# A change to a kernel

A Trainium2 kernel in raw Bass. Each change is traced through the code before it is run; then its result is given, and at the end why.

## The inputs

From the reference program:

~~~python
kernel_name = 'mk_macaron_d2_jaxref_r8_67fc8e'
~~~

The reference program's inputs, by name, type and shape:

~~~text
L0_attn_x: float32 [4, 1024, 128]
L0_attn_W_k: float32 [128, 128]
L0_attn_W_v: float32 [128, 128]
L0_attn_W_o: float32 [128, 128]
L0_ffn_w1: float32 [128, 512]
L0_ffn_b1: float32 [512]
L0_ffn_w2: float32 [512, 128]
L0_ffn_b2: float32 [128]
L1_attn_ln_gamma: float32 [128]
L1_attn_ln_beta: float32 [128]
L1_attn_w_qkv: float32 [3072, 128]
L1_attn_w_out: float32 [128, 1024]
L1_attn_b_out: float32 [128]
L1_ffn_wqkv: float32 [2, 128, 1536]
L1_ffn_q_scale: float32 [2, 64]
L1_ffn_k_scale: float32 [2, 64]
L1_ffn_wo: float32 [2, 512, 128]
L1_ffn_ln_g: float32 [2, 128]
L1_ffn_ln_b: float32 [2, 128]
L1_ffn_w1: float32 [2, 128, 682]
L1_ffn_b1: float32 [2, 682]
L1_ffn_w2: float32 [2, 341, 128]
L1_ffn_b2: float32 [2, 128]
~~~

## The kernel

This version passes the check below. Parts that the changes do not touch are left out, as marked.

~~~python
from contextlib import ExitStack
import concourse.bass as bass
from concourse import mybir
import numpy as np
F32 = mybir.dt.float32
F32R = mybir.dt.float32r
BF16 = mybir.dt.bfloat16
ALU = mybir.AluOpType
ACT = mybir.ActivationFunctionType
AX = mybir.AxisListType
P = 128
B, S = 4, 1024
TPB = S // P
NT = B * TPB
EPS = 1e-5
BIG = -1e30
class Ctx:
    pass
def semaphores(nc, stack, first=100):
    made = []
    def sem(name):
        made.append(stack.enter_context(nc.semaphore(name, num=first + len(made))))
        return made[-1]
# ... lines 24 to 28 left out
        sem, clear = semaphores(nc, st, first=200)
# ... lines 30 to 63 left out
def gelu_ffn(nc, c, w1_d, b1_d, w2_d, b2_d):
# ... lines 65 to 69 left out
    with ExitStack() as st:
        def sb(name, shape, dt=F32):
            return st.enter_context(nc.sbuf_tensor(c.fresh(name), shape, dt))
# ... lines 73 to 81 left out
        sem, clear = semaphores(nc, st)
# ... lines 83 to 100 left out
        with nc.Block() as block:
            @block.gpsimd
            def _(pool):
# ... lines 104 to 106 left out
                bias = half_b2[:].rearrange("p (g e) -> p g e", g=1).broadcast_to([P, G, P])
# ... lines 108 to 111 left out
            def _(dve):
# ... lines 113 to 118 left out
                def sums(i):
                    dve.wait_ge(down_ready, i + 1)
                    dve.wait_ge(x_b2_ready, i + 1)
                    dve.scalar_tensor_tensor(c.X[:, bass.ds(i * G, G), :].rearrange("p g e -> p (g e)"), down[:, 0, :], 0.5,
                                             x_b2[:].rearrange("p g e -> p (g e)"),
                                             ALU.mult, ALU.add).then_inc(x_ready, 1)
                dve.sem_inc(x_ready, 1)
# ... lines 126 to 136 left out
            def _(pe):
                pe.wait_ge(weights, 64)
                def turn(i):
                    pe.wait_ge(xn_ready, i * G + G)
                    for j in range(G):
                        m = pe.transpose(tr[:, 0, j * P:(j + 1) * P], xn[:, j, :], c.ident[:])
                    m.then_inc(tr_ready, 1)
# ... lines 144 to 165 left out
            def _(act):
                act.wait_ge(weights, 64)
                act.sem_inc(hid_ready, CH)
                act.preload_act_table(ACT.Gelu)
                with act.Fori(0, STEPS) as i:
                    for k in range(CH):
                        up = (up0, up1)[k // 2]
                        act.wait_ge(up_ready, i * CH + k + 1)
# ... lines 174 to 230 stand in the diff
                    sp.dma_start(wk[:], wk_d).then_inc(loaded, 16)
# ... lines 232 to 251 stand in the diff
                        for t in range(TPB):
                            m = pe.matmul(c.slots[0][:, t // 4, (t % 4) * P:(t % 4 + 1) * P],
# ... lines 254 to 260 stand in the diff
                        m.then_inc(qT_ready, 1)
# ... lines 262 to 275 stand in the diff
                    dve.wait_ge(loaded, 80)
                    dve.scalar_tensor_tensor(merged[:], c.slots[2][:, 0, 0:P], SCALE, block_mask[:], ALU.mult, ALU.mult)\
# ... lines 278 to 447 stand in the diff
            turned = sem("turned")
            cT_ready = sem("cT_ready")
            y_ready = sem("y_ready")
            x_ready = sem("x_ready")
            cT = [oT[:, 512 * k:512 * k + 512] for k in range(2)]
            G = 4
            with nc.Block() as block:
# ... lines 455 to 472 left out
                def _(act):
                    for i in range(NT // G):
# ... lines 475 to 477 left out
                        act.activation(cT[i % 2], c.slots[i % 2][:, 0, :], ACT.Copy).then_inc(cT_ready, 1)
                @block.vector
                def _(dve):
                    for i in range(NT // G):
                        xs = c.X[:, i * G:(i + 1) * G, :].rearrange("p t d -> p (t d)")
                        dve.wait_ge(y_ready, i + 1)
                        dve.tensor_tensor(xs, c.slots[2 + i % 2][:, 0, :], xs, ALU.add).then_inc(x_ready, 1)
            clear()
def local_layers(nc, c, d):
    HEADS, D, WIN = 8, 64, 64
    PAIRS = HEADS // 2
    LONE = 4
# ... lines 490 to 494 left out
    JOBS = ["next t1", "tq0", "tq1", "tq2", "tq3", "s0", "s1", "s2", "s3", "next qk0", "pt0", "pt1", "pt2", "pt3",
            "o0", "o1", "o2", "o3", "t2", "next v0", "next qk1", "hc", "next v1", "next qk2", "t3", "next v2",
            "next qk3", "up0", "next v3", "up1", "up2", "down"]
    flat = "p a n -> p (a n)"
# ... lines 499 to 501 left out
        return c.slots[JOBS.index(job if job in JOBS else "next " + job) % 4]
    with ExitStack() as st:
        def sb(name, shape, dt=F32):
            return st.enter_context(nc.sbuf_tensor(c.fresh(name), shape, dt))
# ... lines 506 to 515 left out
        centre = sb("centre", [P, P])
# ... lines 517 to 520 left out
        sq = [sb(f"sq{k}", [P, 1024]) for k in range(2)]
# ... lines 522 to 550 left out
        with ExitStack() as st2:
            sem, clear = semaphores(nc, st2)
            h_ready = sem("h_ready")
            loaded = sem("loaded")
# ... lines 555 to 576 left out
        sem, clear = semaphores(nc, st)
        w_qk_loaded = sem("w_qk_loaded")
        w_loaded = sem("w_loaded")
# ... lines 580 to 587 left out
        sq_ready = sem("sq_ready")
# ... lines 589 to 591 left out
        v_ready = sem("v_ready")
        v_out = sem("v_out")
        v_carried = sem("v_carried")
        norm_ready = sem("norm_ready")
# ... lines 596 to 601 left out
        s_ready = sem("s_ready")
# ... lines 603 to 610 left out
        o_ready = sem("o_ready")
# ... lines 612 to 695 left out
                    def values(u, j):
                        if u is FIRST and j >= 2:
                            pe.wait_ge(turn_ready, 3 * (j - 2) + 3)
                        pe.matmul(slot(f"v{j}")[:, 0, :], hT[:, j * P:(j + 1) * P], w_v[:], start=True, stop=True)\
                            .then_inc(v_ready, 1)
# ... lines 701 to 833 left out
                    def values(u, j):
                        if j == 0:
                            act.activation(v_mix[64:P, 0, :], v_mix[64:P, G, :], ACT.Copy).then_inc(v_carried, 1)
                        act.wait_ge(v_ready, G * u + j + 1)
                        own = slot(f"v{j}")[:, 0, :]
                        act.activation(v_mix[0:64, j, :], own[0:64, :], ACT.Copy).then_inc(v_out, 1)
                        if j == G - 1:
                            act.wait_ge(v_carried, u + 1)
                        act.activation(v_mix[64:P, j + 1, :], own[64:P, :], ACT.Copy).then_inc(v_out, 1)
                        act.activation(v[:, j, :], own, ACT.Copy).then_inc(v_out, 1)
                    def norms(u):
                        act.wait_ge(norm2_ready, G * u + G + 2)
                        act.activation(norm[:], norm2[:], ACT.Sqrt).then_inc(norm_ready, 1)
# ... lines 847 to 1049 left out
def normalised_columns(nc, c, dst, gain=None, shift=None, twice=False, loaded=None):
# ... lines 1051 to 1055 left out
        sem, clear = semaphores(nc, st)
# ... lines 1057 to 1089 left out
def causal_attention(nc, c, gain_d, shift_d, w_d, wo_d, bias_d):
    HEADS, D = 16, 64
    PAIRS = HEADS // 2
    UNITS = B * PAIRS
    JOBS = 2 * TPB
    WIDE = JOBS // 2
    USES = JOBS - WIDE // 2
    RING = 8
    T_LAG, PV_LAG = 3, 7
    AHEAD = PV_LAG + 1
    PROJECT = {8: (0,), 9: (1,), 10: (2,), 11: (3,), 12: (4,), 13: (5,)}
    PARTS = (0, 2, 4, 8, 12)
    HALF = S // 2
    flat = "p a n -> p (a n)"
# ... lines 1104 to 1106 left out
        unit, n = n // JOBS, n % JOBS
        return unit * USES + (n if n < WIDE else WIDE + (n - WIDE) // 2)
    with ExitStack() as st:
        def sb(name, shape, dt=F32):
            return st.enter_context(nc.sbuf_tensor(c.fresh(name), shape, dt))
        gain = sb("gain", [P, 1])
        shift = sb("shift", [P, 1])
        bias = sb("bias", [P, P])
        xT = sb("xT", [P, NT * P])
        w = sb("w_qkv", [P, 3, P])
        wo = sb("w_out", [P, P])
# ... lines 1118 to 1126 left out
        inv = sb("inv", [P, JOBS])
        oT = sb("oT", [P, S])
        turn = c.slots[2]
# ... lines 1130 to 1132 left out
            loaded = sem("loaded")
# ... lines 1134 to 1141 left out
        sem, clear = semaphores(nc, st)
        w_loaded = sem("w_loaded")
        wo_loaded = sem("wo_loaded")
        x_ready = sem("x_ready")
        p_ready = sem("p_ready")
        hi_ready = sem("hi_ready")
        lo_ready = sem("lo_ready")
        xv_ready = sem("xv_ready")
        v_ready = sem("v_ready")
        s_ready = sem("s_ready")
        max_ready = sem("max_ready")
        e_ready = sem("e_ready")
        inv_ready = sem("inv_ready")
# ... lines 1155 to 1158 left out
        o_ready = sem("o_ready")
        oT_ready = sem("oT_ready")
# ... lines 1161 to 1164 left out
        with nc.Block() as block:
# ... lines 1166 to 1174 left out
            def _(pe):
# ... lines 1176 to 1192 left out
                def scores(u, n, k, first=False):
                    i, h = tile_of(n), n % 2
                    if n % JOBS < 2:
                        unit = u + n // JOBS
                        pe.wait_ge(lo_ready, PARTS[4] * (unit + 1))
                        pe.wait_ge(v_ready, 2 * unit + h + 1)
                    if not (first and n < 2):
                        pe.wait_ge(e_ready, JOBS * u + n - 1)
                    qi = q[k][h][:, i * P:(i + 1) * P]
                    for bank in range(i // 4 + 1):
                        lo, hi = bank * 512, min((i + 1) * P, bank * 512 + 512)
                        out = c.slots[h][:, bank, 0:hi - lo]
                        pe.matmul(out, qi, k_hi[k][h][:, lo:hi], start=True, stop=False)
                        if bank == i // 4:
                            pe.matmul(c.slots[h][:, bank, hi - lo - P:hi - lo], c.ident_bf[:], c.causal[:],
                                      start=False, stop=False, skip_group_check=True)
                        m = pe.matmul(out, qi, k_lo[k][h][:, lo:hi], start=False, stop=True)
                    m.then_inc(s_ready, 1)
                def transpose(u, n, first=False):
                    r = n % RING
                    pe.wait_ge((scaled_dve, scaled_act)[n % 2], TPB * u + n // 2 + 1)
                    for bank, at, tiles in pieces(n):
                        if not (first and bank_uses(n) == 0):
                            pe.wait_ge(eT_out[bank], USES * u + bank_uses(n))
                        for t in range(tiles):
                            m = pe.transpose(turn[:, bank, t * P:(t + 1) * P], e[r][:, (at + t) * P:(at + t + 1) * P], c.ident[:])
                        m.then_inc(turned[bank], 1)
                def values(u, n, k):
                    i = tile_of(n)
                    if n == 1:
                        pe.wait_ge(x_ready, u + 1)
                    for bank in range(2):
                        pe.wait_ge(eT_out[bank], USES * u + bank_uses(n) + 1)
                    for t in range(i + 1):
                        for h in range(2):
                            m = pe.matmul(o[64 * h:64 * h + 64, i // 4, (i % 4) * P:(i % 4 + 1) * P],
                                          v[k][:, t, 64 * h:64 * h + 64], eT[(n - 1 + h) % RING][:, t * P:(t + 1) * P],
                                          start=(t == 0), stop=(t == i), skip_group_check=True)
                    if i == 0:
                        m.then_inc(o_ready, 1)
# ... lines 1233 to 1259 left out
            def _(dve):
                def low_part(u, m, k):
                    cols = slice(m % 2 * HALF, (m % 2 + 1) * HALF)
                    dve.wait_ge(hi_ready, PARTS[4] * u + PARTS[m + 1])
                    for h in range(2):
                        rows, others = slice(64 * h, 64 * h + 64), slice(64 - 64 * h, P - 64 * h)
# ... lines 1266 to 1273 left out
                def tick(u, n, k):
# ... lines 1275 to 1280 left out
                    last = n - 1
# ... lines 1282 to 1284 left out
                    if last >= 0:
# ... lines 1286 to 1288 left out
                        if last % 2 == 0:
                            dve.wait_ge(inv_ready, JOBS * u + last + 1)
                            part = e[last % RING][:, 0:(tile_of(last) + 1) * P]
# ... lines 1292 to 1315 left out
            def _(act):
                def project_out(u, m, k):
                    cols = slice(m % 2 * HALF, (m % 2 + 1) * HALF)
                    act.wait_ge(p_ready, 6 * u + m + 1)
                    if m >= 4:
                        act.activation(v[k][:, 4 * (m - 4):4 * (m - 3), :].rearrange("p t d -> p (t d)"), c.slots[m % 2][:, 1, :],
                                       ACT.Copy).then_inc(v_ready, 1)
                        return
                    for h in range(2):
                        rows, others = slice(64 * h, 64 * h + 64), slice(64 - 64 * h, P - 64 * h)
                        slot = c.slots[m % 2][rows, 1, :]
                        if m < 2:
                            act.activation(q[k][h][rows, cols], slot, ACT.Copy, scale=D ** -0.5).then_inc(hi_ready, 1)
                        else:
                            for out in (rows, others):
                                act.activation(k_hi[k][h][out, cols], slot, ACT.Copy).then_inc(hi_ready, 1)
                def tick(u, n, k):
                    i, h, col = tile_of(n), n % 2, n % JOBS
                    last = n - 1
# ... lines 1335 to 1339 left out
                    act.activation(e[n % RING][:, 0:(i + 1) * P], c.slots[h][:].rearrange(flat)[:, 0:(i + 1) * P], ACT.Exp,
                                   bias=nmax[:, col:col + 1], accum_out=total[:, col:col + 1]).then_inc(e_ready, 1)
                    if last > 0 and last % 2 == 1:
                        col = last % JOBS
                        act.wait_ge(inv_ready, JOBS * u + last + 1)
                        part = e[last % RING][:, 0:(tile_of(last) + 1) * P]
                        act.activation(part, part, ACT.Copy, scale=inv[:, col:col + 1]).then_inc(scaled_act, 1)
                def evacuate(u, n):
                    for bank, at, tiles in pieces(n):
                        if bank == 1:
                            act.wait_ge(turned[1], USES * u + bank_uses(n) + 1)
                            act.activation(eT[n % RING][:, at * P:(at + tiles) * P], turn[:, 1, 0:tiles * P],
                                           ACT.Copy).then_inc(eT_out[1], 1)
# ... lines 1353 to 1362 left out
            def _(pool):
                wide = bias[:].rearrange("p (t d) -> p t d", t=1).broadcast_to([P, NT, P])
                pool.tensor_tensor(c.X[:], c.X[:], wide, ALU.add).then_inc(x_ready, 1)
                with pool.Fori(0, UNITS) as u:
                    pool.wait_ge(p_ready, 6 * u + 6)
                    pool.tensor_copy(xv[:], xT[:, bass.ds((((u + 1) % UNITS) // PAIRS) * S, S)]).then_inc(xv_ready, 1)
        clear()
# ... lines 1370 to 1384 stand in the diff
    t = np.arange(S, dtype=np.float32)
    freqs = (t[:, None] * inv_freq[None, :]).astype(np.float64)
    growth = ((half + 0.4 * D) / (1.4 * D)).astype(np.float64)[None, :] ** ((t - S // 2) / (WIN // 2)).astype(np.float64)[:, None]
    both = [np.stack([8 * f * growth, f / growth], axis=1) for f in (np.cos(freqs), np.sin(freqs))]
    angles = np.stack([np.concatenate([both[0], both[0]], axis=2), np.concatenate([-both[1], both[1]], axis=2)], axis=1)
    angles = angles.astype(np.float32).reshape(TPB, P, 2, 2, D).transpose(1, 0, 2, 3, 4)
    r, k = np.arange(P)[:, None] % WIN, np.arange(2 * WIN)[None, :]
    second = np.arange(P)[:, None] >= WIN
    place = np.where(second, k, (k + WIN) % (2 * WIN))
    inside = (place >= r) & (place <= r + WIN)
    first = inside & (second | (place >= WIN))
# ... lines 1396 to 1405 stand in the diff
        sem, clear = semaphores(nc, st)
        loaded = sem("loaded")
        constants_ready = sem("constants_ready")
        with nc.Block() as block:
            @block.sync
            def _(sp):
                sp.dma_start(c.X[:], x_d.rearrange("(t p) d -> p t d", p=P)).then_inc(loaded, 16)
                sp.dma_start(c.ident[:], c.const["ident"]).then_inc(loaded, 16)
                sp.dma_start(future[:], c.const["causal"]).then_inc(loaded, 16)
            @block.vector
            def _(dve):
                dve.memset(c.eps[:], EPS).then_inc(constants_ready, 1)
                dve.wait_ge(loaded, 48)
                dve.tensor_copy(c.ident_bf[:], c.ident[:]).then_inc(constants_ready, 1)
                dve.tensor_copy(c.causal[:], future[:]).then_inc(constants_ready, 1)
        clear()
def store_x(nc, c, out_d):
    with ExitStack() as st:
        sem, clear = semaphores(nc, st)
        stored = sem("stored")
        with nc.Block() as block:
            @block.sync
            def _(sp):
                sp.dma_start(out_d.rearrange("(t p) d -> p t d", p=P), c.X[:]).then_inc(stored, 16)
                sp.wait_ge(stored, 16)
def open_ctx(nc, st, const):
    c = Ctx()
    c.const = const
    c.count = [0]
    c.X = st.enter_context(nc.sbuf_tensor("X", [P, NT, P], F32))
    c.ident = st.enter_context(nc.sbuf_tensor("ident", [P, P], F32))
    c.ident_bf = st.enter_context(nc.sbuf_tensor("ident_bf", [P, P], BF16))
    c.causal = st.enter_context(nc.sbuf_tensor("causal", [P, P], BF16))
# ... lines 1439 to 1441 left out
    c.second = st.enter_context(nc.sbuf_tensor("second", [P, NT], F32))
    c.rstd = st.enter_context(nc.sbuf_tensor("rstd", [P, NT], F32))
    c.eps = st.enter_context(nc.sbuf_tensor("eps", [P, 1], F32))
    c.slots = [st.enter_context(nc.psum_tensor(f"slot{k}", [P, 2, 512], F32)) for k in range(4)]
    def fresh(name):
        c.count[0] += 1
        return f"{name}_{c.count[0]}"
    c.fresh = fresh
# ... lines 1450 to 1460 stand in the diff
    half[:, :, 0, :hid], half[:, :, 1, :hid] = w1[:, :, :hid], w1[:, :, hid:]
    bias = np.zeros((n, 2, chunks * P), b1.dtype)
    bias[:, 0, :hid], bias[:, 1, :hid] = b1[:, :hid], b1[:, hid:]
    down = np.zeros((n, chunks * P, P), w2.dtype)
    down[:, :hid] = w2
    small = np.concatenate([ln_g[:, None], ln_b[:, None], bias.reshape(n, 2 * chunks, P)], axis=1).transpose(0, 2, 1)
    qk = np.stack([q_scale, k_scale], axis=1)
    scales = np.stack([qk, np.concatenate([qk[:, :, 32:], qk[:, :, :32]], axis=2)], axis=1)
    return {
# ... lines 1470 to 1474 left out
        "small": np.ascontiguousarray(small),
        "b2": np.ascontiguousarray(np.broadcast_to(b2[:, None, :], (n, P, P))),
        "scales": np.ascontiguousarray(np.broadcast_to(scales[:, None], (n, P, 2, 2, 64))),
    }
def macaron(nc, d, out_d):
    with ExitStack() as st:
        c = open_ctx(nc, st, {k[6:]: d[k] for k in d if k.startswith("const_")})
# ... lines 1482 to 1488 stand in the diff
        local_layers(nc, c, local)
        store_x(nc, c, out_d)
def kernel(**inputs):
    import concourse.bacc as bacc
    from concourse.bass_utils import run_bass_kernel_spmd
    a = {k: np.asarray(v) for k, v in inputs.items()}
    flipped = lambda m: np.ascontiguousarray(m.T)
    rows = lambda r: np.ascontiguousarray(np.broadcast_to(r, (P, r.shape[0])))
    causal_w, causal_wo = causal_layout(a["L1_attn_w_qkv"], a["L1_attn_w_out"])
    names = ["wqkv", "q_scale", "k_scale", "wo", "ln_g", "ln_b", "w1", "b1", "w2", "b2"]
    data = {
        "x": a["L0_attn_x"].reshape(NT * P, P),
# ... lines 1501 to 1507 stand in the diff
    data.update({"local_" + k: v for k, v in local_layout(*[a["L1_ffn_" + n] for n in names]).items()})
    data.update({"const_" + k: v for k, v in host_constants().items()})
    nc = bacc.Bacc("TRN2", target_bir_lowering=False, num_devices=1)
    arrays = {f"in_{k}_dram": np.ascontiguousarray(v) for k, v in data.items()}
    d = {k: nc.dram_tensor(f"in_{k}_dram", v.shape, mybir.dt.from_np(v.dtype), kind="ExternalInput").ap()
# ... lines 1513 to 1517 left out
~~~

## The check

Each version is built for the chip and then run in the instruction-level simulator with its race detector on. The run must end, and the outputs must be finite and agree with the reference within bounds. A version can fail by a data race, a semaphore race, a deadlock, NaN or inf, wrong values, a read of memory that it has not written, or a refusal by the build. The simulator fills memory that was never written with NaN and refuses most reads of bytes that still belong to an earlier tile.

## Change 1, to the kernel above

~~~diff
--- before.py
+++ after.py
@@ -174,57 +174,61 @@
                         act.activation(hid[:, k, :], up[:, k % 2, :], ACT.Gelu,
                                        bias=b1[:, k:k + 1]).then_inc(hid_ready, 1)
         clear()
-def distance_attention(nc, c, wk_d, wv_d, wo_d, rep_d, sel_d, masks_d):
+def distance_attention(nc, c, wk_d, wv_d, wo_d, sel_d):
     HEADS, D = 16, 8
     SCALE = float(np.float32(1) / np.sqrt(np.float32(D)))
     GROUP = 4
-    UNITS = B * HEADS // GROUP
-    JOBS = TPB * GROUP
-    AHEAD = 6
-    VALUES = {GROUP * t + 5 + 2 * half + (t + half == 0): (t, half) for t in range(TPB) for half in range(2)}
-    SIDES = {8: (0, 0), 12: (0, 1), 20: (1, 0), 24: (1, 1)}
+    GROUPS = HEADS // GROUP
+    JOBS = 2 * TPB * 2
+    RING = 3
+    E_RING = 8
+    V_LAG = 4
+    TURN = 4
+    ROWS = 36
+    flat = "p a n -> p (a n)"
+    def place(n):
+        return n // (2 * TPB), n // 2 % TPB, n % 2
     with ExitStack() as st:
         def sb(name, shape, dt=F32):
             return st.enter_context(nc.sbuf_tensor(c.fresh(name), shape, dt))
         wk = sb("wk", [P, P])
         wo_eff = sb("w_eff", [P, P])
-        xT = sb("xT", [P, NT * P])
-        sqT = sb("sqT", [P, NT * P])
         q_all = sb("q_all", [P, NT, HEADS, D])
-        bias_all = sb("bias_all", [P, NT, HEADS])
-        rep = [sb(f"rep{k}", [P, 2, P]) for k in range(2)]
-        sel = [sb(f"sel{k}", [P, 2, P]) for k in range(2)]
-        masks = sb("masks", [P, 8])
-        key_parts = sb("key_parts", [P, S], F32R)
+        q_hi = sb("q_hi", [P, NT * P], F32R)
+        q_lo = sb("q_lo", [P, NT * P], F32R)
+        n_hl = sb("n_hl", [P, NT * P], F32R)
         query = [[sb(f"query{k}{p}", [P, S], F32R) for p in range(2)] for k in range(2)]
-        keys = [[sb(f"keys{k}{j}", [P, S], F32R) for j in range(GROUP)] for k in range(2)]
+        keys = [[sb(f"keys{k}{p}", [P, S], F32R) for p in range(2)] for k in range(2)]
         v = [sb(f"v{k}", [P, TPB, GROUP, 32]) for k in range(2)]
-        bias = [sb(f"bias{k}", [P, TPB, GROUP]) for k in range(2)]
-        e = [sb(f"e{r}", [P, S]) for r in range(2 * GROUP)]
         oT = sb("oT", [P, S])
-        inv = sb("inv", [P, TPB, GROUP])
+        inv = sb("inv", [P, 2, 4, GROUP])
         ctx_all = sb("ctx_all", [P, NT, P])
-        flat = "p a n -> p (a n)"
         with ExitStack() as st2:
             sem, clear = semaphores(nc, st2, first=150)
             loaded = sem("loaded")
             q_ready = sem("q_ready")
             q_out = sem("q_out")
             qT_ready = sem("qT_ready")
-            sqT_ready = sem("sqT_ready")
+            hi_ready = sem("hi_ready")
+            lo_ready = sem("lo_ready")
             sq_ready = sem("sq_ready")
             norm_ready = sem("norm_ready")
-            bias_ready = sem("bias_ready")
+            norm_hi_ready = sem("norm_hi_ready")
+            norm_lo_ready = sem("norm_lo_ready")
             cross_ready = sem("cross_ready")
             merged_ready = sem("merged_ready")
             eff_ready = sem("eff_ready")
             eff_out = sem("eff_out")
-            v_clear = sem("v_clear")
-            wv = st2.enter_context(nc.sbuf_tensor(c.fresh("wv"), [P, P], F32))
-            wo = st2.enter_context(nc.sbuf_tensor(c.fresh("wo"), [P, P], F32))
-            block_mask = st2.enter_context(nc.sbuf_tensor(c.fresh("block_mask"), [P, P], F32))
-            merged = st2.enter_context(nc.sbuf_tensor(c.fresh("merged"), [P, P], F32))
-            sq = e[0]
+            cleared = sem("cleared")
+            def sb2(name, shape, dt=F32):
+                return st2.enter_context(nc.sbuf_tensor(c.fresh(name), shape, dt))
+            xT = sb2("xT", [P, NT * P])
+            wv = sb2("wv", [P, P])
+            wo = sb2("wo", [P, P])
+            block_mask = sb2("block_mask", [P, P])
+            sel = sb2("sel", [P, HEADS])
+            merged = sb2("merged", [P, P])
+            sq = [sb2(f"sq{k}", [P, S]) for k in range(2)]
             with nc.Block() as block:
                 @block.sync
                 def _(sp):
@@ -232,20 +236,32 @@
                     sp.dma_start(wv[:], wv_d).then_inc(loaded, 16)
                     sp.dma_start(wo[:], wo_d).then_inc(loaded, 16)
                     sp.dma_start(block_mask[:], c.const["block_mask"]).then_inc(loaded, 16)
-                    sp.dma_start(masks[:], masks_d).then_inc(loaded, 16)
+                    sp.dma_start(sel[:], sel_d).then_inc(loaded, 16)
             normalised_columns(nc, c, xT)
             with nc.Block() as block:
                 @block.gpsimd
                 def _(pool):
                     for k in range(2):
-                        pool.memset(v[k][:], 0.0).then_inc(v_clear, 1)
-                    pool.wait_ge(v_clear, 2)
+                        pool.memset(v[k][:], 0.0).then_inc(cleared, 1)
+                        for p in range(2):
+                            pool.memset(query[k][p][:].bitcast(F32), 1.0).then_inc(cleared, 1)
+                            pool.memset(keys[k][p][:].bitcast(F32), 1.0).then_inc(cleared, 1)
+                    pool.wait_ge(cleared, 10)
                     for k in range(2):
-                        pool.memset(v[k][:, :, :, D:D + 1], 1.0).then_inc(v_clear, 1)
+                        pool.memset(v[k][:, :, :, D:D + 1], 1.0).then_inc(cleared, 1)
                 @block.tensor
                 def _(pe):
                     pe.wait_ge(loaded, 80)
                     pe.matmul(c.slots[2][:, 0, 0:P], wv[:], wk[:], start=True, stop=True).then_inc(cross_ready, 1)
+                    def norms(b):
+                        pe.wait_ge(sq_ready, b + 1)
+                        if b:
+                            pe.wait_ge(norm_hi_ready, b)
+                            pe.wait_ge(norm_lo_ready, b)
+                        for half in range(2):
+                            m = pe.matmul(c.slots[2][0:HEADS, half, :], sel[:], sq[b % 2][:, half * 512:half * 512 + 512],
+                                          start=True, stop=True)
+                        m.then_inc(norm_ready, 1)
                     for b in range(B):
                         if b:
                             pe.wait_ge(q_out, b)
@@ -254,7 +270,8 @@
                                           xT[:, (b * TPB + t) * P:(b * TPB + t + 1) * P], wk[:], start=True, stop=True)
                         m.then_inc(q_ready, 1)
                         if b:
-                            pe.wait_ge(sqT_ready, b)
+                            pe.wait_ge(sq_ready, b)
+                            pe.wait_ge(lo_ready, b)
                         for half in range(2):
                             m = pe.matmul(c.slots[1][:, half, :], wk[:], xT[:, b * S + half * 512:b * S + half * 512 + 512],
                                           start=True, stop=True)
@@ -262,14 +279,27 @@
                         if b == 0:
                             pe.wait_ge(merged_ready, 1)
                             pe.matmul(c.slots[3][:, 0, 0:P], merged[:], wo[:], start=True, stop=True).then_inc(eff_ready, 1)
+                        if b:
+                            norms(b - 1)
+                    norms(B - 1)
                 @block.scalar
                 def _(act):
+                    def norm_out(b):
+                        act.wait_ge(norm_ready, b + 1)
+                        act.activation(n_hl[0:HEADS, b * S:(b + 1) * S], c.slots[2][0:HEADS].rearrange(flat),
+                                       ACT.Copy).then_inc(norm_hi_ready, 1)
                     for b in range(B):
                         act.wait_ge(q_ready, b + 1)
                         act.activation(q_all[:, b * TPB:(b + 1) * TPB, :, :].rearrange("p t h d -> p (t h d)"),
                                        c.slots[0][:].rearrange(flat), ACT.Copy).then_inc(q_out, 1)
                         act.wait_ge(qT_ready, b + 1)
-                        act.activation(sqT[:, b * S:(b + 1) * S], c.slots[1][:].rearrange(flat), ACT.Square).then_inc(sqT_ready, 1)
+                        act.activation(q_hi[:, b * S:(b + 1) * S], c.slots[1][:].rearrange(flat), ACT.Copy).then_inc(hi_ready, 1)
+                        if b >= 2:
+                            act.wait_ge(norm_ready, b - 1)
+                        act.activation(sq[b % 2][:], c.slots[1][:].rearrange(flat), ACT.Square).then_inc(sq_ready, 1)
+                        if b:
+                            norm_out(b - 1)
+                    norm_out(B - 1)
                 @block.vector
                 def _(dve):
                     dve.wait_ge(cross_ready, 1)
@@ -278,170 +308,153 @@
                        .then_inc(merged_ready, 1)
                     dve.wait_ge(eff_ready, 1)
                     dve.tensor_copy(wo_eff[:], c.slots[3][:, 0, 0:P]).then_inc(eff_out, 1)
+                    def norm_low(b):
+                        cols = slice(b * S, (b + 1) * S)
+                        dve.wait_ge(norm_hi_ready, b + 1)
+                        dve.tensor_tensor(n_hl[32:32 + HEADS, cols], c.slots[2][0:HEADS].rearrange(flat),
+                                          n_hl[0:HEADS, cols].bitcast(F32), ALU.subtract).then_inc(norm_lo_ready, 1)
                     for b in range(B):
-                        tiles = slice(b * TPB, (b + 1) * TPB)
-                        rows = q_all[:, tiles, :, :].rearrange("p t h d -> p (t h d)")
-                        dve.wait_ge(q_out, b + 1)
+                        cols = slice(b * S, (b + 1) * S)
+                        dve.wait_ge(hi_ready, b + 1)
+                        dve.tensor_tensor(q_lo[:, cols], c.slots[1][:].rearrange(flat), q_hi[:, cols].bitcast(F32),
+                                          ALU.subtract).then_inc(lo_ready, 1)
                         if b:
-                            dve.wait_ge(norm_ready, b)
-                        dve.tensor_tensor(sq[:], rows, rows, ALU.mult).then_inc(sq_ready, 1)
-                        dve.wait_ge(sq_ready, b + 1)
-                        dve.tensor_reduce(bias_all[:, tiles, :].rearrange("p t h -> p (t h)"),
-                                          sq[:].rearrange("p (g d) -> p g d", d=D), AX.X, ALU.add).then_inc(norm_ready, 1)
-                    dve.wait_ge(norm_ready, B)
-                    dve.tensor_scalar(bias_all[:], bias_all[:], -SCALE, None, ALU.mult).then_inc(bias_ready, 1)
+                            norm_low(b - 1)
+                    norm_low(B - 1)
             clear()
         with ExitStack() as st2:
             sem, clear = semaphores(nc, st2)
-            w_loaded = sem("w_loaded")
-            p_ready = sem("p_ready")
-            step_dve = sem("step_dve")
-            p_out = sem("p_out")
-            sides_ready = sem("sides_ready")
+            stacked = sem("stacked")
             v_ready = sem("v_ready")
             s_ready = sem("s_ready")
             e_ready = sem("e_ready")
             o_ready = sem("o_ready")
-            o_out = sem("o_out")
+            oT_out = sem("oT_out")
             oT_ready = sem("oT_ready")
             inv_ready = sem("inv_ready")
             ctx_ready = sem("ctx_ready")
+            DMAS = 10 * GROUP
+            e = [st2.enter_context(nc.sbuf_tensor(c.fresh(f"e{r}"), [P, S], F32)) for r in range(E_RING)]
+            def over_units(engine, unit, rest=None):
+                for g in range(GROUPS):
+                    unit(0, g, first=(g == 0))
+                with engine.Fori(1, B - 1) as b:
+                    for g in range(GROUPS):
+                        unit(b, g)
+                for g in range(GROUPS):
+                    unit(B - 1, g, last=(g == GROUPS - 1))
             with nc.Block() as block:
                 @block.sync
                 def _(sp):
-                    def load(u, k):
-                        sp.dma_start(rep[k][:], rep_d[bass.ds(u % 4, 1)].rearrange("a p c m -> (a p) c m")).then_inc(w_loaded, 16)
-                        sp.dma_start(sel[k][:], sel_d[bass.ds(u % 4, 1)].rearrange("a p c m -> (a p) c m")).then_inc(w_loaded, 16)
-                    load(0, 0)
-                    with sp.Fori(0, UNITS // 2) as i:
-                        for k in range(2):
-                            sp.wait_ge(p_ready, 4 * i + 2 * k + 2)
-                            load(2 * i + k + 1, 1 - k)
+                    def stack(b, g, first=False, last=False):
+                        k, cols = g % 2, bass.ds(b * S, S)
+                        if not first and not (isinstance(b, int) and b == 0 and g == 1):
+                            sp.wait_ge(s_ready, JOBS * (GROUPS * b + g - 1))
+                        for j in range(GROUP):
+                            to, head = 64 * (j % 2), GROUP * g + j
+                            q_to, k_to = query[k][j // 2], keys[k][j // 2]
+                            hi, lo = (part[D * head:D * head + D, cols].bitcast(F32) for part in (q_hi, q_lo))
+                            for part, (for_q, for_k) in enumerate(((hi, hi), (lo, hi), (hi, lo), (lo, lo))):
+                                at = to + part * D
+                                sp.dma_start(q_to[at:at + D, :].bitcast(F32), for_q).then_inc(stacked, 16)
+                                sp.dma_start(k_to[at:at + D, :].bitcast(F32), for_k).then_inc(stacked, 16)
+                            norms = n_hl[head:head + 33:32, cols].bitcast(F32)
+                            sp.dma_start(q_to[to + 32:to + 34, :].bitcast(F32), norms).then_inc(stacked, 16)
+                            sp.dma_start(k_to[to + 34:to + 36, :].bitcast(F32), norms).then_inc(stacked, 16)
+                    over_units(sp, stack)
                 @block.gpsimd
                 def _(pool):
-                    def rows(u, k):
-                        tiles = bass.ds((u // 4 % B) * TPB, TPB)
-                        pool.tensor_copy(v[k][:, :, :, 0:D], q_all[:, tiles, bass.ds(u % 4 * GROUP, GROUP), :]).then_inc(v_ready, 1)
-                        pool.tensor_copy(bias[k][:], bias_all[:, tiles, bass.ds(u % 4 * GROUP, GROUP)]).then_inc(v_ready, 1)
-                    rows(0, 0)
-                    with pool.Fori(0, UNITS // 2) as i:
-                        for k in range(2):
-                            pool.wait_ge(o_ready, 2 * i + k + 1)
-                            rows(2 * i + k + 1, 1 - k)
+                    def rows(b, g, first=False, last=False):
+                        k, tiles = g % 2, bass.ds(b * TPB, TPB)
+                        if not first and not (isinstance(b, int) and b == 0 and g == 1):
+                            pool.wait_ge(o_ready, 2 * (GROUPS * b + g - 1))
+                        pool.tensor_copy(v[k][:, :, :, 0:D], q_all[:, tiles, GROUP * g:GROUP * g + GROUP, :]).then_inc(v_ready, 1)
+                    over_units(pool, rows)
                 @block.tensor
                 def _(pe):
-                    def sides(u, k, p, half):
-                        if p == 0 and half == 0:
-                            pe.wait_ge(w_loaded, 32 * u + 32)
-                        pe.wait_ge(p_out, 2 * u + p + 1)
-                        cols = (u // 4 % B) * S
-                        pe.matmul(c.slots[2][:, half, :], rep[k][:, p, :], xT[:, bass.ds(cols + half * 512, 512)],
-                                  start=True, stop=False)
-                        m = pe.matmul(c.slots[2][:, half, :], sel[k][:, p, :], sqT[:, bass.ds(cols + half * 512, 512)],
-                                      start=False, stop=True)
-                        if half == 1:
-                            m.then_inc(p_ready, 1)
-                    def scores(u, k, n):
-                        t, j = n % JOBS // GROUP, n % GROUP
-                        if n % JOBS in (0, 2):
-                            pe.wait_ge(sides_ready, 2 * (u + n // JOBS) + n % JOBS // 2 + 2)
+                    def scores(b, g, n, first):
+                        u, k = GROUPS * b + g, g % 2
+                        half, t, p = place(n)
+                        if n == 0:
+                            pe.wait_ge(stacked, 16 * DMAS * (u + 1))
+                        if not (first and n < RING):
+                            pe.wait_ge(e_ready, JOBS * u + n - (1 if n < 2 else 2))
+                        out = c.slots[n % RING]
+                        for h in range(2):
+                            rows = slice(64 * h, 64 * h + ROWS)
+                            m = pe.matmul(out[:, h, :], keys[k][p][rows, t * P:(t + 1) * P],
+                                          query[k][p][rows, half * 512:half * 512 + 512], start=True, stop=True)
+                        m.then_inc(s_ready, 1)
+                    def values(b, g, n):
+                        u, k = GROUPS * b + g, g % 2
+                        half, t, _ = place(n)
                         pe.wait_ge(e_ready, JOBS * u + n + 1)
-                        for half in range(2):
-                            m = pe.matmul(c.slots[n % 2][:, half, :], keys[k][j][:, t * P:(t + 1) * P],
-                                          query[k][j // 2][:, half * 512:half * 512 + 512], start=True, stop=True)
-                        m.then_inc(s_ready, 1)
-                    def values(u, k, t, half):
-                        pe.wait_ge(e_ready, JOBS * u + 2 + GROUP * t + GROUP)
-                        if t == 0 and half == 0:
-                            pe.wait_ge(v_ready, 2 * u + 2)
-                            pe.wait_ge(ctx_ready, u + 1)
+                        if t == 0:
+                            if half == 0:
+                                pe.wait_ge(v_ready, u + 1)
+                            if not (isinstance(u, int) and u == 0):
+                                pe.wait_ge(ctx_ready, 2 * u + half - 1)
                         for j in range(GROUP):
                             m = pe.matmul(c.slots[3][32 * j:32 * j + 32, half, :], v[k][:, t, j, :],
-                                          e[GROUP * (t % 2) + j][:, half * 512:half * 512 + 512],
+                                          e[(n - 1 + j // 2) % E_RING][:, j % 2 * 512:j % 2 * 512 + 512],
                                           start=(t == 0), stop=(t == TPB - 1), skip_group_check=True)
-                        if t == TPB - 1 and half == 1:
+                        if t == TPB - 1:
                             m.then_inc(o_ready, 1)
-                    def turn(u):
-                        pe.wait_ge(o_out, u + 1)
-                        for t in range(TPB):
-                            m = pe.transpose(c.slots[3][:, t // 4, (t % 4) * P:(t % 4 + 1) * P], oT[:, t * P:(t + 1) * P], c.ident[:])
+                    def turn(b, g, half):
+                        u = GROUPS * b + g
+                        pe.wait_ge(oT_out, 2 * u + half + 1)
+                        for t in range(4):
+                            m = pe.transpose(c.slots[3][:, half, t * P:(t + 1) * P], oT[:, half * 512 + t * P:half * 512 + (t + 1) * P],
+                                             c.ident[:])
                         m.then_inc(oT_ready, 1)
-                    pe.sem_inc(o_ready, 1)
-                    for p in range(2):
-                        for half in range(2):
-                            sides(0, 0, p, half)
-                    for n in range(AHEAD):
-                        scores(0, 0, n)
-                    with pe.Fori(0, UNITS // 2) as i:
-                        for k in range(2):
-                            u = 2 * i + k
-                            for n in range(AHEAD, JOBS + AHEAD):
-                                scores(u, k if n < JOBS else 1 - k, n)
-                                if n in VALUES:
-                                    values(u, k, *VALUES[n])
-                                if n in SIDES:
-                                    sides(u + 1, 1 - k, *SIDES[n])
-                            turn(u)
+                    def after(b, g, n, first):
+                        def back(m):
+                            if m >= 0:
+                                return b, g, m
+                            if first:
+                                return None
+                            return (b, g - 1, m + JOBS) if g else (b - 1, GROUPS - 1, m + JOBS)
+                        done = back(n - V_LAG)
+                        if done and done[2] % 2 == 1:
+                            values(*done)
+                        done = back(n - V_LAG - TURN)
+                        if done and done[2] % (2 * TPB) == 2 * TPB - 1:
+                            turn(done[0], done[1], done[2] // (2 * TPB))
+                    def unit(b, g, first=False, last=False):
+                        for n in range(JOBS):
+                            scores(b, g, n, first)
+                            after(b, g, n, first)
+                        if last:
+                            for n in range(JOBS, JOBS + V_LAG + TURN):
+                                if (n - V_LAG) < JOBS and (n - V_LAG) % 2 == 1:
+                                    values(b, g, n - V_LAG)
+                            turn(b, g, 1)
+                    over_units(pe, unit)
                 @block.scalar
                 def _(act):
-                    act.sem_inc(e_ready, 2)
                     act.preload_act_table(ACT.Exp)
-                    def exp(u, k, n):
-                        t, j = n % JOBS // GROUP, n % GROUP
-                        if n % JOBS == 0:
-                            act.wait_ge(v_ready, 2 * (u + n // JOBS) + 2)
-                        act.wait_ge(s_ready, JOBS * u + n + 1)
-                        act.activation(e[n % (2 * GROUP)][:], c.slots[n % 2][:].rearrange(flat), ACT.Exp,
-                                       bias=bias[k][:, t, j:j + 1]).then_inc(e_ready, 1)
-                    for n in range(AHEAD):
-                        exp(0, 0, n)
-                    with act.Fori(0, UNITS // 2) as i:
-                        for k in range(2):
-                            for n in range(AHEAD, JOBS + AHEAD):
-                                exp(2 * i + k, k if n < JOBS else 1 - k, n)
+                    def unit(b, g, first=False, last=False):
+                        u = GROUPS * b + g
+                        for n in range(JOBS):
+                            act.wait_ge(s_ready, JOBS * u + n + 1)
+                            act.activation(e[n % E_RING][:], c.slots[n % RING][:].rearrange(flat), ACT.Exp,
+                                           scale=2 * SCALE).then_inc(e_ready, 1)
+                    over_units(act, unit)
                 @block.vector
                 def _(dve):
-                    OWN = 5
-                    def sides(u, k, p):
-                        slot = c.slots[2][:].rearrange(flat)
-                        quarter = query[k][p]
-                        own = OWN * (2 * u + p)
-                        dve.wait_ge(p_ready, 2 * u + p + 1)
-                        dve.wait_ge(sides_ready, 2 * u + p + 1)
-                        dve.tensor_scalar(key_parts[:], slot, 2 * SCALE, None, ALU.mult).then_inc(step_dve, 1)
-                        dve.tensor_scalar(quarter[:], slot, masks[:, 6:7], None, ALU.mult).then_inc(step_dve, 1)
-                        dve.wait_ge(step_dve, own + 1)
-                        dve.scalar_tensor_tensor(key_parts[64:P, :], slot[64:P, :], 2 * SCALE, key_parts[64:P, :].bitcast(F32),
-                                                 ALU.mult, ALU.subtract).then_inc(step_dve, 1)
-                        dve.wait_ge(step_dve, own + 2)
-                        for r in (32, 96):
-                            dve.scalar_tensor_tensor(quarter[r:r + 32, :], slot[r:r + 32, :], masks[r:r + 32, 6:7],
-                                                     quarter[r:r + 32, :].bitcast(F32), ALU.mult, ALU.subtract)\
-                               .then_inc(step_dve if r == 32 else p_out, 1)
-                        dve.wait_ge(step_dve, own + 3)
-                        for j in range(2):
-                            m = dve.tensor_scalar(keys[k][2 * p + j][:], key_parts[:].bitcast(F32), masks[:, 2 * j:2 * j + 1],
-                                                  masks[:, 2 * j + 1:2 * j + 2], ALU.mult, ALU.add)
-                            m.then_inc(step_dve if j == 0 else sides_ready, 1)
-                    dve.sem_inc(p_out, 1)
-                    dve.sem_inc(ctx_ready, 1)
-                    dve.sem_inc(sides_ready, 1)
-                    sides(0, 0, 0)
-                    sides(0, 0, 1)
-                    with dve.Fori(0, UNITS // 2) as i:
-                        for k in range(2):
-                            u = 2 * i + k
-                            sides(u + 1, 1 - k, 0)
-                            sides(u + 1, 1 - k, 1)
-                            dve.wait_ge(o_ready, u + 2)
-                            dve.tensor_copy(oT[:], c.slots[3][:].rearrange(flat)).then_inc(o_out, 1)
-                            dve.wait_ge(oT_ready, u + 1)
-                            rows = c.slots[3][:].rearrange("p a (t j d) -> p (a t) j d", j=GROUP, d=32)
-                            dve.reciprocal(inv[:], rows[:, :, :, D]).then_inc(inv_ready, 1)
-                            dve.wait_ge(inv_ready, u + 1)
-                            dst = ctx_all[:, bass.ds((u // 4) * TPB, TPB), bass.ds(u % 4 * 32, 32)]
+                    def unit(b, g, first=False, last=False):
+                        u = GROUPS * b + g
+                        for half in range(2):
+                            dve.wait_ge(o_ready, 2 * u + half + 1)
+                            dve.tensor_copy(oT[:, half * 512:half * 512 + 512], c.slots[3][:, half, :]).then_inc(oT_out, 1)
+                            dve.wait_ge(oT_ready, 2 * u + half + 1)
+                            rows = c.slots[3][:, half, :].rearrange("p (t j d) -> p t j d", j=GROUP, d=32)
+                            dve.reciprocal(inv[:, half], rows[:, :, :, D]).then_inc(inv_ready, 1)
+                            dve.wait_ge(inv_ready, 2 * u + half + 1)
+                            dst = ctx_all[:, bass.ds(b * TPB + 4 * half, 4), 32 * g:32 * g + 32]
                             dve.tensor_tensor(dst.rearrange("p t (j d) -> p t j d", d=D), rows[:, :, :, 0:D],
-                                              inv[:].unsqueeze(3).broadcast_to([P, TPB, GROUP, D]), ALU.mult).then_inc(ctx_ready, 1)
+                                              inv[:, half].unsqueeze(3).broadcast_to([P, 4, GROUP, D]), ALU.mult).then_inc(ctx_ready, 1)
+                    over_units(dve, unit)
             clear()
         with ExitStack() as st2:
             sem, clear = semaphores(nc, st2)
@@ -1370,15 +1383,7 @@
 def host_constants():
     eye = np.eye(P, dtype=np.float32)
     future = np.triu(np.full((P, P), BIG, np.float32), 1)
-    sel = np.zeros((4, P, 2, 4, 32), np.float32)
-    for head in range(16):
-        sel[head // 4, head * 8:head * 8 + 8, head // 2 % 2, :, 16 + head % 2] = 1
-    masks = np.zeros((4, 32, 8), np.float32)
-    for j in range(2):
-        masks[:, 8 * j:8 * j + 8, 2 * j] = 1
-        masks[0:2, 16 + j, 2 * j + 1] = -1
-    masks[:, :, 6] = 1
-    masks[:, 16:18, 6] = np.float32(1) / np.sqrt(np.float32(8))
+    sel = np.kron(np.eye(16, dtype=np.float32), np.full((8, 1), -0.5, np.float32))
     D, WIN = 64, 64
     half = np.arange(0, D, 2, dtype=np.float32)
     inv_freq = np.float32(1) / np.float32(10000) ** (half / np.float32(D))
@@ -1396,10 +1401,15 @@
     band = np.stack([np.tile(np.where(m, np.float32(0), np.float32(BIG)), (1, 4)) for m in (first, inside)], axis=1)
     flags = np.tile(np.array([[0, 1]], np.float32), (P, 1))
     centre = eye - np.float32(1) / np.float32(P)
+    half_eye = np.concatenate([np.eye(64, dtype=np.float32)] * 2)
+    none, every = np.zeros((P, 64), np.float32), np.full((P, 64), BIG, np.float32)
+    corner_tri = np.concatenate([np.triu(np.full((64, 64), BIG, np.float32), 1)] * 2)
+    corner = np.stack([np.stack([np.concatenate([half_eye, none], 1), np.concatenate([none, half_eye], 1)], axis=1),
+                       np.stack([np.concatenate([corner_tri, every], 1), np.concatenate([none, corner_tri], 1)], axis=1)], axis=1)
     block_mask = np.kron(np.eye(16, dtype=np.float32), np.ones((8, 8), np.float32))
-    return {"ident": eye, "sel": sel.reshape(4, P, 2, P), "masks": masks.reshape(P, 8), "block_mask": block_mask,
+    return {"ident": eye, "sel": sel, "block_mask": block_mask,
             "angles": np.ascontiguousarray(angles), "band": band.astype(np.float32), "flags": flags,
-            "centre": centre, "causal": future}
+            "centre": centre, "causal": future, "corner": np.ascontiguousarray(corner)}
 def load_x(nc, c, x_d):
     with ExitStack() as st:
         future = st.enter_context(nc.sbuf_tensor(c.fresh("future"), [P, P], F32))
@@ -1450,11 +1460,6 @@
     return c
 def causal_layout(w_qkv, w_out):
     return np.ascontiguousarray(w_qkv.reshape(3, 8, P, P).transpose(1, 3, 0, 2)), np.ascontiguousarray(w_out.T.reshape(8, P, P))
-def distance_layout(W_k):
-    wT = W_k.T.reshape(P, 4, 2, 16)
-    rep = np.zeros((4, P, 2, 4, 32), W_k.dtype)
-    rep[:, :, :, :, 0:16] = wT.transpose(1, 0, 2, 3)[:, :, :, None, :]
-    return rep.reshape(4, P, 2, P)
 def local_layout(wqkv, q_scale, k_scale, wo, ln_g, ln_b, w1, b1, w2, b2):
     n, hid, chunks = wqkv.shape[0], w2.shape[1], 3
     half = np.zeros((n, P, 2, chunks * P), w1.dtype)
@@ -1482,7 +1487,7 @@
         local = {k[6:]: d[k] for k in d if k.startswith("local_")}
         load_x(nc, c, d["x"])
         gelu_ffn(nc, c, d["ffn_w1"], d["ffn_b1"], d["ffn_w2"], d["ffn_b2"])
-        distance_attention(nc, c, d["dist_wk"], d["dist_wv"], d["dist_wo"], d["dist_rep"], c.const["sel"], c.const["masks"])
+        distance_attention(nc, c, d["dist_wk"], d["dist_wv"], d["dist_wo"], c.const["sel"])
         gelu_ffn(nc, c, d["ffn_w1"], d["ffn_b1"], d["ffn_w2"], d["ffn_b2"])
         local_layers(nc, c, local)
         causal_attention(nc, c, d["causal_gain"], d["causal_shift"], d["causal_w"], d["causal_wo"], d["causal_bias"])
@@ -1501,7 +1506,7 @@
         "ffn_w1": a["L0_ffn_w1"], "ffn_b1": flipped(a["L0_ffn_b1"].reshape(-1, P)),
         "ffn_w2": a["L0_ffn_w2"], "ffn_b2": rows(a["L0_ffn_b2"]),
         "dist_wk": flipped(a["L0_attn_W_k"]), "dist_wv": flipped(a["L0_attn_W_v"]),
-        "dist_wo": flipped(a["L0_attn_W_o"]), "dist_rep": distance_layout(a["L0_attn_W_k"]),
+        "dist_wo": flipped(a["L0_attn_W_o"]),
         "causal_gain": a["L1_attn_ln_gamma"].reshape(P, 1), "causal_shift": a["L1_attn_ln_beta"].reshape(P, 1),
         "causal_w": causal_w, "causal_wo": causal_wo, "causal_bias": rows(a["L1_attn_b_out"]),
     }
~~~

### Trace

1. Hunks in order.
   - The signature drops the rep and mask inputs. JOBS is now 32, RING 3, E_RING 8, V_LAG 4, TURN 4, ROWS 36.
   - New SBUF: `q_hi`, `q_lo`, `n_hl`, stacked `query`/`keys`; `xT`, `sq` and `sel` move to an inner stack.
   - The pool clears `v`, `query` and `keys`.
   - Setup: PE gains `norms` in slot 2. ACT writes `q_hi`, `sq` and the high norms. DVE writes `q_lo` and the low norms from slots 1 and 2.
   - Main phase: SP stacks rows by DMA on `stacked`, scores use slots 0 to 2, values and turns use slot 3, and `over_units` peels the first and last batch.
   - Host: `sel` becomes [128,16], `corner` is added, `distance_layout` goes.

2. Are the new shapes and arithmetic right?
   - `sel` is kron of a 16-eye with an [8,1] of -0.5, so `norms` gives -0.5|q|² for 16 heads.
   - Per head, four 8-row parts multiply (hi,hi), (lo,hi), (hi,lo), (lo,lo), which sums to q·k.
   - Query rows 32-33 hold the norm pair against key ones, and key rows 34-35 hold it against query ones.
   - `scale=2 * SCALE` then gives -SCALE times the squared distance, which is at most about 0 and 0 on the diagonal, so no overflow.
   - All 36 rows read are written: the memset of 1.0 comes first, in an earlier Block, then the DMAs.
   - `corner` concatenates [128,64] halves consistently and no printed line reads it.

3. Space: the long-lived tensors are q_all, q_hi, q_lo, n_hl and ctx_all at 16 KiB each, query and keys 16 each, v 8, oT 4, wk and wo_eff 1, about 125 KiB. X adds 16. The inner stack adds about 26 KiB in setup or 32 KiB of `e` later. That is well under 208 KiB, though unseen context tensors are not counted.

4. Setup semaphores at b=0, 1, 3.
   - At b=1 PE waits `q_out` 1, then `sq_ready` 1 and `lo_ready` 1 before slot 1 is rewritten; both readers are covered.
   - `norms(0)` waits `sq_ready` 1; the earlier `merged_ready` wait frees slot 2 from the cross product.
   - `sq[b % 2]` at b=2 waits `norm_ready` 1, so norms(0) is done.
   - `norm_low` waits `norm_hi_ready`, and PE waits both counts before reusing slot 2. No cycle appears through `norms(3)`.

5. Do ACT and DVE meet on slot 1? ACT copies `q_hi` and increments `hi_ready`; it then runs `act.activation(sq[b % 2][:], c.slots[1][:]..., ACT.Square)`. DVE waits only `hi_ready` and subtracts from the same two banks. Nothing orders the two. The Trainium skill's PSUM page says even a ScalarE read against a VectorE read on one bank and quadrant collides. This is a real hazard on the chip. Both accesses are reads, however, so whether the detector reports it is uncertain. It stays open as a possible bank conflict.

6. Score ring. At n=0 of unit u, slot 0 was last read by job 30 of u-1, needing `e_ready` 32u-1; the wait is n-1, giving 32u-1. At n=1, slot 1 held job 31 and the wait is 32u. At n=3, the wait 32u+1 covers job 0. At n=31 the wait 32u+29 covers job 28. The ring holds. The two row tiles write different banks, `out[:, h, :]`.

7. `e` ring. ACT writing `e[n % 8]` must follow values for n-8. `s_ready` for n follows, in PE order, everything through the values call for n-5, which includes n-7. The PE page states matmuls complete in program order, so this closes.

8. Slot 3.
   - `values` at (u, half) waits `ctx_ready` 2u+half-1, exactly the finish of (u-1, half).
   - For u=0 the wait is skipped and the banks are fresh.
   - Half 0 is turned at n=26; half 1 finishes at n=3 of the next unit and turns at n=10, before half 1 is needed again at n=21.
   - The last unit runs values 29 and 31, then `turn(b, g, 1)`. No deadlock.

9. Pool: `rows` at unit U waits `o_ready` 2(U-1), meaning unit U-2 is finished with that `v` buffer. PE waits `v_ready` u+1. The buffer reuse is covered.

10. Stack DMAs. Per head there are 8 part copies and 2 norm copies, so 40 per unit, matching `DMAS = 10 * GROUP`; each unit adds 640. Buffer reuse: unit U waits `s_ready` 32(U-1), so all scores through U-2 are done. The data buffers are protected.

11. Is `stacked` itself sound? Units 0 and 1 are both exempt from the wait: `not first and not (... b == 0 and g == 1)`. SP therefore issues 80 copies worth 1280 with no wait between them. PE waits `pe.wait_ge(stacked, 16 * DMAS * (u + 1))`, which is 640 for unit 0. Increments from unit 1's copies can supply part of that 640 while some of unit 0's copies are outstanding.

12. Does queue order rescue it? The DMA page says completion is not FIFO per issuing engine, and that DMAs in flight sharing one semaphore can pass a wait early. These copies touch 8 or 2 partitions, so k is small, and on HWDGE the remaining 16-k increments are posted immediately. No other wait sits between `stacked` 640 and the first matmul on `keys[0]`.

13. Middle trips: unit 2 is issued after `s_ready` 32, when unit 1's copies may still be in flight, and PE's wait of 1280 for unit 1 can then be helped by unit 2. The removed loader issued the next load only after `p_ready` of the current unit, whose matmul had already waited `w_loaded`, so only one load was ever pending. That ordering went away with the block. The same wait can release PE onto half-loaded stacks, a data race as a consequence.

14. Other operands: `n_hl[32:48]` is written by DVE with both inputs starting at partition 0, one in PSUM and one in SBUF, which is legal. DMA sources use a partition step of 32 only in dim 0, and the F32 bitcast on both sides avoids a cast on the SP queue. Acceptance of float32r operands filled by DMA rests on the builder and is not settled here.

15. Weighing: the `stacked` count is ambiguous on every schedule that overlaps units 0 and 1, and SP issues them back to back. The slot 1 read pair comes earlier in the program but is read against read. The forecast is a semaphore race on `stacked`, with a PSUM bank conflict in setup as the next candidate.

Verdict before the run: it fails with a semaphore race (chance of passing: 13 in 100).

### Result

The version failed with a data race.

~~~text
PsumBankConflict: PSUM bank conflict (core 0): DVE READ(slot1) and the earlier Activation READ(slot1) both use PSUM bank 2, partitions 0-31, and nothing orders them: the earlier instruction is Activation instruction #45 and engine DVE is only synchronized with Activation instructions through #44.
Prior Instruction I-922 : ACT Activation out=[dt.float32@sq0_35_set:[[1024, 128], [1, 1024]]] in=[dt.float32@slot1_set:[[1024, 128], [1, 1024]], 0, 1, 0] func=ActivationFunctionType.Square  update:S[sq_ready]++1
Current Instruction I-956 : DVE TensorTensor wait:S[hi_ready]>=1 out=[dt.float32r@q_lo_14_set:[[4096, 128], [1, 1024]]] in=[dt.float32@slot1_set:[[1024, 128], [1, 1024]], dt.float32@q_hi_13_set:[[4096, 128], [1, 1024]]] op=AluOpType.subtract  update:S[lo_ready]++1
~~~

## Why change 1 failed

Another version passed the same check. Against the failing version:

~~~diff
--- before.py
+++ after.py
@@ -316,6 +316,7 @@
                     for b in range(B):
                         cols = slice(b * S, (b + 1) * S)
                         dve.wait_ge(hi_ready, b + 1)
+                        dve.wait_ge(sq_ready, b + 1)
                         dve.tensor_tensor(q_lo[:, cols], c.slots[1][:].rearrange(flat), q_hi[:, cols].bitcast(F32),
                                           ALU.subtract).then_inc(lo_ready, 1)
                         if b:
@@ -324,7 +325,7 @@
             clear()
         with ExitStack() as st2:
             sem, clear = semaphores(nc, st2)
-            stacked = sem("stacked")
+            stacked = [sem("stacked_even"), sem("stacked_odd")]
             v_ready = sem("v_ready")
             s_ready = sem("s_ready")
             e_ready = sem("e_ready")
@@ -356,11 +357,11 @@
                             hi, lo = (part[D * head:D * head + D, cols].bitcast(F32) for part in (q_hi, q_lo))
                             for part, (for_q, for_k) in enumerate(((hi, hi), (lo, hi), (hi, lo), (lo, lo))):
                                 at = to + part * D
-                                sp.dma_start(q_to[at:at + D, :].bitcast(F32), for_q).then_inc(stacked, 16)
-                                sp.dma_start(k_to[at:at + D, :].bitcast(F32), for_k).then_inc(stacked, 16)
+                                sp.dma_start(q_to[at:at + D, :].bitcast(F32), for_q).then_inc(stacked[k], 16)
+                                sp.dma_start(k_to[at:at + D, :].bitcast(F32), for_k).then_inc(stacked[k], 16)
                             norms = n_hl[head:head + 33:32, cols].bitcast(F32)
-                            sp.dma_start(q_to[to + 32:to + 34, :].bitcast(F32), norms).then_inc(stacked, 16)
-                            sp.dma_start(k_to[to + 34:to + 36, :].bitcast(F32), norms).then_inc(stacked, 16)
+                            sp.dma_start(q_to[to + 32:to + 34, :].bitcast(F32), norms).then_inc(stacked[k], 16)
+                            sp.dma_start(k_to[to + 34:to + 36, :].bitcast(F32), norms).then_inc(stacked[k], 16)
                     over_units(sp, stack)
                 @block.gpsimd
                 def _(pool):
@@ -376,7 +377,7 @@
                         u, k = GROUPS * b + g, g % 2
                         half, t, p = place(n)
                         if n == 0:
-                            pe.wait_ge(stacked, 16 * DMAS * (u + 1))
+                            pe.wait_ge(stacked[k], 16 * DMAS * (GROUPS // 2 * b + g // 2 + 1))
                         if not (first and n < RING):
                             pe.wait_ge(e_ready, JOBS * u + n - (1 if n < 2 else 2))
                         out = c.slots[n % RING]
~~~

The message names slot 1. ACT instruction #45 is `act.activation(sq[b % 2][:], c.slots[1][:].rearrange(flat), ACT.Square)`; the DVE instruction is the `ALU.subtract` that writes `q_lo` from the same slot.

ACT first copies slot 1 into `q_hi` and raises `hi_ready`, then issues the Square. DVE waits only `hi_ready` at `b + 1`, so in the first trip it is ordered after the copy and not after the Square. That matches "only synchronized with Activation instructions through #44". Both instructions read both banks of slot 1 on 128 partitions.

The deciding rule is in the message and in the Trainium skill's PSUM page: two engines on one bank and quadrant collide, reads against reads included.

In the earlier kernel, the only printed reader of slot 1 in this setup loop was one ACT Square; DVE read `q_all` from SBUF.

The added `dve.wait_ge(sq_ready, b + 1)` makes DVE wait for the Square to complete. This cures the conflict, since the next matmul into slot 1 already waits for `lo_ready`.

A chip would be exposed too: the PSUM page measured `PSUM_COLLISION` and mostly wrong data from colliding ScalarE and VectorE reads. This kernel on a chip: not run.

The trace in hindsight. Step 5 found the exact pair and the missing order, then weakened it: "Both accesses are reads, however, so whether the detector reports it is uncertain." The page quoted in the same step includes reads against reads, so the doubt had no support.

Step 15 then ranked this second. The setup Block runs before the phase that holds `stacked`, and `hi_ready` is raised just before the Square, so the unordered pair is met first.

Steps 11 to 13 describe a second fault. The DMA page supports it, but this run stopped earlier, so it is not run. The passing version does not have it: each parity has its own semaphore, and unit U+2 is issued only after the scores of unit U, which waited for that semaphore's full count.

Step 7 names the calls loosely. Values run only for odd jobs, so for odd n the latest is n-6 and the needed one is n-8. The conclusion stands.

Step 8 misplaces the turns. `done = back(n - V_LAG - TURN)` lags by 8 jobs, so half 0 (last job 15) is turned at n=23, not 26, and half 1 (last job 31) at n=7 of the next unit, not 10. Its conclusion stands too, since n=7 is before n=21.

To carry over. When a change gives a PSUM slot a second reader on another engine, check that every access of the first engine to the same bank and quadrant is ordered against it, reads included, and not only the access that produced the value it needs.
